# A change to a kernel

A Trainium2 kernel in Tile for eight cores. Each change is traced through the code before it is run; then its result is given, and at the end why.

## The reference

~~~python
import numpy as np
import jax
import jax.numpy as jnp
def _softmax(x, axis=-1):
    return jax.nn.softmax(x, axis=axis)
def _gelu(x):
    return jax.nn.gelu(x, approximate=True)
def _silu(x):
    return jax.nn.silu(x)
def _sigmoid(x):
    return jax.nn.sigmoid(x)
def _layernorm(x, axis=-1, eps=1e-05):
    m = jnp.mean(x, axis=axis, keepdims=True)
    v = jnp.var(x, axis=axis, keepdims=True)
    return (x - m) / jnp.sqrt(v + eps)
def _scatter_add(tgt, idx, src, axis=0):
    return tgt.at[idx].add(src)
def _segment_sum(src, seg, n):
    return jax.ops.segment_sum(src, seg, n)
kernel_name = 'mk_xattn_ffn_d1_seqx_r4_8832a4'
def setup_float32(seed: int=0):
    np.random.seed(seed)
    _w = jnp.asarray
    def _rec_inputs():
        import jax
        import jax.numpy as jnp
        _rk = jax.random.key(0)
        x = -0.0002928 + 1 * jax.random.normal(jax.random.fold_in(_rk, 1), (16, 128, 256), jnp.float32)
        _lenS = 128 - jax.random.randint(jax.random.fold_in(_rk, 7), (16,), 0, max(1, 128 // 4) + 1, jnp.int32)
        _lenS2 = 128 - jax.random.randint(jax.random.fold_in(_rk, 8), (16,), 0, max(1, 128 // 4) + 1, jnp.int32)
        _ctx_1024P = jax.random.normal(jax.random.fold_in(_rk, 11), (16, 16, 256), jnp.float32)
        _ctx_1024c = jax.random.dirichlet(jax.random.fold_in(_rk, 511), 0.3 * jnp.ones((16,), jnp.float32), (16, 128))
        _ctx_1024t = jnp.einsum('bsk,bkd->bsd', _ctx_1024c, _ctx_1024P)
        _ctx_1024t = _ctx_1024t * jax.lax.rsqrt(jnp.mean(jnp.square(_ctx_1024t)) + 1e-12) * 0.953939
        ctx_1024 = -1.39393e-06 + 0.999914 * (_ctx_1024t + 0.3 * jax.random.normal(jax.random.fold_in(_rk, 611), (16, 128, 256), jnp.float32))
        return (x, ctx_1024)
    x, ctx_1024 = _rec_inputs()
    def _L0_xattn_setup():
        import jax, jax.numpy as jnp
        import numpy as np
        D_MODEL = 256
        H = 16
        D_K = D_MODEL // H
        key = jax.random.key(0)
        ks = jax.random.split(key, 11)
        B, S = (2, 512)
        scale = 1.0 / np.sqrt(D_MODEL)
        inp = {'q': jax.random.normal(ks[0], (B, S, D_MODEL), jnp.float32), 'k': jax.random.normal(ks[1], (B, S, D_MODEL), jnp.float32), 'v': jax.random.normal(ks[2], (B, S, D_MODEL), jnp.float32), 'w_q': jax.random.normal(ks[3], (D_MODEL, D_MODEL), jnp.float32) * scale, 'b_q': jnp.zeros((D_MODEL,), jnp.float32), 'w_k': jax.random.normal(ks[4], (D_MODEL, D_MODEL), jnp.float32) * scale, 'b_k': jnp.zeros((D_MODEL,), jnp.float32), 'w_v': jax.random.normal(ks[5], (D_MODEL, D_MODEL), jnp.float32) * scale, 'b_v': jnp.zeros((D_MODEL,), jnp.float32), 'w_o': jax.random.normal(ks[6], (D_MODEL, D_MODEL), jnp.float32) * scale, 'b_o': jnp.zeros((D_MODEL,), jnp.float32)}
        return inp
    _L0_xattn_all = _L0_xattn_setup()
    _L0_xattn_in = {k: v for k, v in _L0_xattn_all.items() if k in ('w_q', 'b_q', 'w_k', 'b_k', 'w_v', 'b_v', 'w_o', 'b_o')}
    del _L0_xattn_all
    def _L0_ffn_setup():
        import jax, jax.numpy as jnp
        import numpy as np
        import math
        BETA = 0.9
        THRESHOLD = 1.0
        NUM_STEPS = 5
        ALPHA = 2.0
        @jax.custom_vjp
        def spike_fn(u):
            return (u > 0).astype(u.dtype)
        def _spike_fwd(u):
            return (spike_fn(u), u)
        def _spike_bwd(u, g):
            s = jnp.pi / 2.0 * ALPHA * u
            return (g * (ALPHA / 2.0) / (1.0 + s * s),)
        spike_fn.defvjp(_spike_fwd, _spike_bwd)
        key = jax.random.key(0)
        k1, k2, k3 = jax.random.split(key, 3)
        n_embd = 256
        x = jax.random.normal(k1, (4, 512, n_embd), dtype=jnp.float32)
        W_fc = jax.random.normal(k2, (4 * n_embd, n_embd), dtype=jnp.float32) / math.sqrt(n_embd)
        W_proj = jax.random.normal(k3, (n_embd, 4 * n_embd), dtype=jnp.float32) / math.sqrt(4 * n_embd)
        return {'x': x, 'W_fc': W_fc, 'W_proj': W_proj}
    _L0_ffn_all = _L0_ffn_setup()
    _L0_ffn_in = {k: v for k, v in _L0_ffn_all.items() if k in ('W_fc', 'W_proj')}
    del _L0_ffn_all
    return {'x': x, 'ctx_1024': ctx_1024, 'L0_xattn_w_q': _L0_xattn_in['w_q'], 'L0_xattn_b_q': _L0_xattn_in['b_q'], 'L0_xattn_w_k': _L0_xattn_in['w_k'], 'L0_xattn_b_k': _L0_xattn_in['b_k'], 'L0_xattn_w_v': _L0_xattn_in['w_v'], 'L0_xattn_b_v': _L0_xattn_in['b_v'], 'L0_xattn_w_o': _L0_xattn_in['w_o'], 'L0_xattn_b_o': _L0_xattn_in['b_o'], 'L0_ffn_W_fc': _L0_ffn_in['W_fc'], 'L0_ffn_W_proj': _L0_ffn_in['W_proj']}
def reference_float32(x, ctx_1024, L0_xattn_w_q, L0_xattn_b_q, L0_xattn_w_k, L0_xattn_b_k, L0_xattn_w_v, L0_xattn_b_v, L0_xattn_w_o, L0_xattn_b_o, L0_ffn_W_fc, L0_ffn_W_proj):
    import jax
    import jax.numpy as jnp
    def _L0_xattn_ref(q, k, v, w_q, b_q, w_k, b_k, w_v, b_v, w_o, b_o):
        import jax, jax.numpy as jnp
        import numpy as np
        D_MODEL = 256
        H = 16
        D_K = D_MODEL // H
        B, S, _ = q.shape
        def proj(x, w, b):
            y = x @ w.T + b
            return y.reshape(B, S, H, D_K).transpose(0, 2, 1, 3)
        Q = proj(q, w_q, b_q)
        K = proj(k, w_k, b_k)
        V = proj(v, w_v, b_v)
        scores = jnp.einsum('bhsd,bhtd->bhst', Q, K) / jnp.sqrt(jnp.float32(D_K))
        attn = jax.nn.softmax(scores, axis=-1)
        out = jnp.einsum('bhst,bhtd->bhsd', attn, V)
        out = out.transpose(0, 2, 1, 3).reshape(B, S, H * D_K)
        return out @ w_o.T + b_o
    def _L0_ffn_ref(x, W_fc, W_proj):
        import jax, jax.numpy as jnp
        import numpy as np
        import math
        BETA = 0.9
        THRESHOLD = 1.0
        NUM_STEPS = 5
        ALPHA = 2.0
        @jax.custom_vjp
        def spike_fn(u):
            return (u > 0).astype(u.dtype)
        def _spike_fwd(u):
            return (spike_fn(u), u)
        def _spike_bwd(u, g):
            s = jnp.pi / 2.0 * ALPHA * u
            return (g * (ALPHA / 2.0) / (1.0 + s * s),)
        spike_fn.defvjp(_spike_fwd, _spike_bwd)
        h = jnp.square(jax.nn.relu(jnp.einsum('bsd,fd->bsf', x, W_fc)))
        y = jnp.einsum('bsf,df->bsd', h, W_proj)
        def step(mem, _):
            reset = jax.lax.stop_gradient(spike_fn(mem - THRESHOLD))
            mem_new = BETA * mem + y - reset * THRESHOLD
            spk = spike_fn(mem_new - THRESHOLD)
            return (mem_new, spk)
        mem0 = jnp.zeros_like(y)
        _, spks = jax.lax.scan(step, mem0, None, length=NUM_STEPS)
        return jnp.sum(spks, axis=0) / NUM_STEPS
    x = x + _L0_xattn_ref(_layernorm(x, axis=-1), ctx_1024, ctx_1024, L0_xattn_w_q, L0_xattn_b_q, L0_xattn_w_k, L0_xattn_b_k, L0_xattn_w_v, L0_xattn_b_v, L0_xattn_w_o, L0_xattn_b_o)
    x = x + _L0_ffn_ref(_layernorm(x, axis=-1), L0_ffn_W_fc, L0_ffn_W_proj)
    return x
_drawn_inputs = setup_float32
def setup_float32(seed=0):
    import zlib
    import numpy as np
    out = dict(_drawn_inputs(seed))
    spreads = {'L0_xattn_b_q': (0.0, 0.289),
     'L0_xattn_b_k': (0.0, 0.8),
     'L0_xattn_b_v': (0.0, 0.1),
     'L0_xattn_b_o': (0.0, 0.1)}
    factors = {}
    for name, (base, spread) in spreads.items():
        noise = np.random.default_rng([zlib.crc32(name.encode()), seed]).standard_normal(out[name].shape)
        drawn = base * np.exp(spread * noise) if base else spread * noise
        out[name] = jnp.asarray(drawn.astype(out[name].dtype))
    for name, factor in factors.items():
        out[name] = (out[name] * factor).astype(out[name].dtype)
    return out
def setup_inputs():
    return {k: jnp.asarray(v).astype(jnp.bfloat16) for k, v in setup_float32(0).items()}
def reference(**inputs):
    out = reference_float32(**{k: v.astype(jnp.float32) for k, v in inputs.items()})
    return jax.tree.map(lambda v: v.astype(jnp.bfloat16), out)
~~~

## The kernel

This version passes the check below.

~~~python
from contextlib import ExitStack
import concourse.tile as tile
from concourse import bass, mybir
from concourse.libnrt import (
    PhysicalAddress,
    get_dma_mask_from_physical,
    logical_to_physical_core_id,
)
CORES = 8
EPS = 1e-5
ALL = ("core_a", "core_b", "hbm")
def input_shard_spec():
    return {
        "x": (ALL, None, None), "ctx_1024": (ALL, None, None),
        "L0_ffn_W_fc": (ALL, None), "L0_ffn_W_proj": (None, ALL),
    }
def lif_thresholds(beta=0.9, steps=5):
    def count(y):
        mem, n = 0.0, 0
        for _ in range(steps):
            mem = beta * mem + y - (1.0 if mem > 1.0 else 0.0)
            n += mem > 1.0
        return n
    out = []
    for k in range(1, steps + 1):
        lo, hi = 0.0, 4.0
        for _ in range(80):
            mid = 0.5 * (lo + hi)
            lo, hi = (lo, mid) if count(mid) >= k else (mid, hi)
        out.append(lo)
    return out
def kernel(tc: tile.TileContext, ins: dict, outs: list) -> None:
    nc = tc.nc
    bf, f32, i32 = mybir.dt.bfloat16, mybir.dt.float32, mybir.dt.int32
    Alu, Act = mybir.AluOpType, mybir.ActivationFunctionType
    P, D, H, F, NB = 128, 256, 16, 1024, 2
    S5 = 5.0
    out = outs[0]
    with (
        tc.sbuf_pool(name="const", bufs=1) as cp,
        tc.sbuf_pool(name="work", bufs=2) as wp,
        tc.psum_pool(name="psum", bufs=1) as ps,
    ):
        ring, taken = list(range(8)), [0]
        def bank(shape, dt=f32, at=None):
            if at is None:
                at = ring.pop(0)
                ring.append(at)
            taken[0] += 1
            return ps.tile(shape, dt, name=f"s{taken[0]}", offset=2048 * at)
        def vcopy(dst, src):
            nc.vector.tensor_copy(dst, src)
        def acopy(dst, src):
            nc.scalar.copy(dst, src)
        def mm(dst, lhsT, rhs, start=True, stop=True, **kw):
            nc.tensor.matmul(dst, lhsT=lhsT, rhs=rhs, start=start, stop=stop, **kw)
        with tc.manual_schedule(), ExitStack() as ctx_stack:
            def load(name, ap, shape):
                t = cp.tile(shape, bf, name=name)
                nc.sync.dma_start(out=t[:], in_=ap)
                return t
            def wload(n):
                return load(n, ins["L0_xattn_" + n][:, :].rearrange("(c p) d -> p c d", p=P), [P, 2, D])
            x = load("x_sb", ins["x"][:, :, :].rearrange("b s d -> s b d"), [P, NB, D])
            ctx = load("ctx_sb", ins["ctx_1024"][:, :, :].rearrange("b s d -> s b d"), [P, NB, D])
            wk, wq = wload("w_k"), wload("w_q")
            wfc = load("wfc", ins["L0_ffn_W_fc"][:, :], [P, 1, D])
            wpr = load("wpr", ins["L0_ffn_W_proj"][:, :].rearrange("(c p) f -> p c f", p=P), [P, 2, P])
            wv, wo = wload("w_v"), wload("w_o")
            WS = (176, 80)
            CS = (slice(0, WS[0]), slice(WS[0], D))
            bqk = cp.tile([P, D], bf, name="bqk")
            bvo = cp.tile([P, D], bf, name="bvo")
            def bload(eng, t, i, n):
                eng.dma_start(out=t[i:i + 1, :], in_=ins["L0_xattn_" + n][:].unsqueeze(0))
            junk = cp.tile([P, D], bf, name="junk")
            nc.vector.memset(junk[:], 0.5)
            for t in (bqk, bvo):
                nc.vector.memset(t[:].bitcast(mybir.dt.uint32), 0)
            nc.vector.memset(bvo[32:33, CS[1]], 0.5)
            ident = cp.tile([P, P], bf, name="ident")
            nc.gpsimd.memset(ident[:], 1.0)
            nc.gpsimd.affine_select(
                out=ident[:], in_=ident[:], pattern=[[1, P]], compare_op=Alu.is_equal,
                fill=0.0, base=0, channel_multiplier=-1,
            )
            pidx = cp.tile([P, 1], i32, name="pidx")
            nc.gpsimd.iota(pidx[:], pattern=[[0, 1]], base=0, channel_multiplier=1)
            bload(nc.gpsimd, bqk, 0, "b_k")
            bload(nc.gpsimd, bqk, 1, "b_q")
            bload(nc.gpsimd, bvo, 0, "b_v")
            bload(nc.gpsimd, bvo, 1, "b_o")
            def warm(n, cols=D):
                wt = bank([P, D])
                for _ in range(n):
                    mm(wt[:, :cols], junk[:, :P], junk[:, :cols])
            warm(11)
            mhalf = cp.tile([P, 1], f32, name="mhalf")
            nc.vector.memset(mhalf[:], -0.5)
            V = cp.tile([P, NB, H, 17], bf, name="V")
            nc.vector.memset(V[:, :, :, 16:17], 1.0)
            pbit = cp.tile([P, 1], i32, name="pbit")
            nc.vector.tensor_scalar(pbit[:], pidx[:], 16, None, Alu.bitwise_and)
            mask = cp.tile([P, 2], f32, name="mask")
            nc.vector.tensor_scalar(mask[:, 1:2], pbit[:], 0.25 / 16, None, Alu.mult)
            nc.vector.tensor_scalar(mask[:, 0:1], mask[:, 1:2], -1.0, 0.25, Alu.mult, Alu.add)
            cen = cp.tile([P, 2, D], bf, name="cen")
            nc.vector.memset(cen[:], -1.0 / D)
            wmine = cp.tile([P, 4, P], bf, name="wmine")
            wall = cp.tile([P, CORES, 4 * P], bf, name="wall")
            every = [cp.tile([P, CORES - 1, D], bf, name=f"every{b}") for b in range(NB)]
            cc = ctx_stack.enter_context(tc.collective(
                replica_groups=[list(range(CORES))], shared_outs=[t[:] for t in (wall, *every)], sems=1 + NB))
            stats = cp.tile([P, NB, 6], f32, name="stats")
            mv = cp.tile([P, NB, 2], f32, name="mv")
            rstd = cp.tile([P, NB], f32, name="rstd")
            xn = cp.tile([P, NB, D], bf, name="xn")
            xc = cp.tile([P, NB, D], bf, name="xc")
            for b in range(NB):
                nc.vector.bn_stats(stats[:, b, :], x[:, b, :])
                nc.vector.bn_aggr(mv[:, b, :], stats[:, b, :])
                nc.vector.tensor_scalar(rstd[:, b:b + 1], mv[:, b, 1:2], EPS, None, Alu.add)
                nc.gpsimd.tensor_tensor(rstd[:, b:b + 1], rstd[:, b:b + 1], mhalf[:], Alu.pow)
            def norm_apply(b):
                nc.vector.tensor_scalar(
                    xn[:, b, :], x[:, b, :], mv[:, b, 0:1], rstd[:, b:b + 1], Alu.subtract, Alu.mult
                )
            def center(b):
                nc.gpsimd.tensor_tensor(
                    xc[:, b, :], x[:, b, :], mv[:, b, 0:1].to_broadcast([P, D]), Alu.subtract)
            def transposed(dst, src, rs, cs, copy, at=None):
                pt = bank([P, len(cs), len(rs), P], bf, at)
                for i, c in enumerate(cs):
                    for j, r in enumerate(rs):
                        nc.tensor.transpose(pt[:, i, j, :], src[:, r, c * P:(c + 1) * P], ident[:])
                to = dst[:, cs[0]:cs[-1] + 1, rs[0] * P:(rs[-1] + 1) * P]
                if copy is None:
                    return lambda eng: eng(to, pt[:].rearrange("p c r q -> p c (r q)"))
                copy(to, pt[:].rearrange("p c r q -> p c (r q)"))
            def sq(name):
                return cp.tile([P, 2, D], bf, name=name)
            ctxT, xnT, wkT, wqT, wvT, woT, woC = (
                sq(n) for n in ("ctxT", "xnT", "wkT", "wqT", "wvT", "woT", "woC"))
            K = cp.tile([P, 2, D], bf, name="K")
            Q = cp.tile([P, 2, 2, D], bf, name="Q")
            kept = {}
            def keep(name, b, shape, dt=bf):
                if (name, b) not in kept:
                    kept[name, b] = cp.tile(shape, dt, name=f"{name}{b}")
                return kept[name, b]
            def bsl(b):
                return slice(b * P, (b + 1) * P)
            def proj(pt, wT, actT, bias, b, c):
                mm(pt, bqk[:, c * P:(c + 1) * P], pick(bias), True, False)
                for k in range(2):
                    mm(pt, wT[:, k, c * P:(c + 1) * P], actT[:, k, bsl(b)], False, k == 1)
            def kproj(b, copy):
                kt = bank([P, 2, P])
                for c in range(2):
                    proj(kt[:, c, :], wkT, ctxT, 0, b, c)
                copy(K[:, :, bsl(b)], kt[:])
            def qproj(b, c, eng):
                qt = bank([P, P])
                proj(qt[:], wqT, xnT, 1, b, c)
                if eng == "v":
                    nc.vector.tensor_tensor(
                        Q[:, c, :, bsl(b)], qt[:].unsqueeze(1).to_broadcast([P, 2, P]),
                        mask[:].unsqueeze(2).to_broadcast([P, 2, P]), Alu.mult)
                else:
                    for i in range(2):
                        nc.scalar.mul(Q[:, c, i, bsl(b)], qt[:], mask[:, i:i + 1])
            def qproj_both(b):
                qt = bank([P, 2, P])
                for c in range(2):
                    proj(qt[:, c, :], wqT, xnT, 1, b, c)
                nc.vector.tensor_tensor(
                    Q[:, :, :, bsl(b)], qt[:].unsqueeze(2).to_broadcast([P, 2, 2, P]),
                    mask[:].unsqueeze(1).unsqueeze(3).to_broadcast([P, 2, 2, P]), Alu.mult)
            E = {}
            def scores(b, j):
                sc = bank([P, 2, 2, P])
                for c in range(2):
                    mm(sc[:, c, :, :], K[32 * j:32 * j + 32, c, bsl(b)], Q[32 * j:32 * j + 32, c, :, bsl(b)],
                       tile_position=(32 * j, 0))
                e = cp.tile([P, 2, 2, P], bf, name=f"e{b}{j}")
                nc.scalar.activation(e[:], sc[:], Act.Exp)
                E[b, j] = e
            def values():
                vt = bank([P, NB, D])
                for b in range(NB):
                    mm(vt[:, b, :], pick(0), bvo[:], True, False)
                    for k in range(2):
                        mm(vt[:, b, :], ctxT[:, k, bsl(b)], wvT[:, k, :], False, k == 1)
                nc.vector.tensor_scalar(
                    V[:, :, :, 0:16], vt[:].rearrange("p b (h e) -> p b h e", e=16), S5, None, Alu.mult)
            def pick(i, n=P, of=ident):
                return of[:, i:i + 1].to_broadcast([P, n])
            theta = cp.tile([P, 5], f32, name="theta")
            theta_eps = cp.tile([P, 5], f32, name="theta_eps")
            for k, th in enumerate(lif_thresholds()):
                nc.gpsimd.memset(theta[:, k:k + 1], th)
                nc.gpsimd.memset(theta_eps[:, k:k + 1], th * EPS * S5 * S5)
            identh = cp.tile([P, P], bf, name="identh")
            nc.gpsimd.tensor_scalar(identh[:], ident[:], 0.5, None, Alu.mult)
            ident5 = cp.tile([P, P], bf, name="ident5")
            nc.gpsimd.tensor_scalar(ident5[:], ident[:], S5, None, Alu.mult)
            sel = cp.tile([P, 1], bf, name="sel")
            heads = cp.tile([P, 2, 8], bf, name="heads")
            K_SCALE, NORM_LIMIT = 1.0 / 64, 8.0
            for i, scale in enumerate((K_SCALE, 1.0)):
                nc.gpsimd.memset(heads[:, i, :], scale)
            for base, step, sign in ((0, 16, -1), (15, 16, 1)):
                nc.gpsimd.affine_select(
                    out=heads[:], in_=heads[:], pattern=[[0, 2], [sign * step, 8]], compare_op=Alu.is_ge,
                    fill=0.0, base=base, channel_multiplier=-sign,
                )
            ones = cp.tile([P, 1], bf, name="ones")
            nc.gpsimd.memset(ones[:], 1.0)
            mean_w = cp.tile([P, 1], bf, name="mean_w")
            nc.gpsimd.memset(mean_w[:], 1.0 / D)
            transposed(ctxT, ctx, (0, 1), (0, 1), acopy)
            transposed(wkT, wk, (0, 1), (0, 1), acopy)
            norm_apply(0)
            transposed(wqT, wq, (0, 1), (0, 1), vcopy)
            transposed(xnT, xn, (0,), (0, 1), vcopy)
            norm_apply(1)
            for c in range(2):
                nc.gpsimd.tensor_scalar(cen[:, c, c * P:(c + 1) * P], ident[:], -1.0 / D, None, Alu.add)
            kproj(0, acopy)
            browc = cp.tile([P, D], bf, name="browc")
            bsum = cp.tile([P, 1], f32, name="bsum")
            bmean = cp.tile([P, 1], f32, name="bmean")
            nc.vector.reduce_sum(bsum[:], bvo[:], axis=mybir.AxisListType.X)
            nc.gpsimd.tensor_scalar(bmean[:], bsum[:], 1.0 / D, None, Alu.mult)
            qproj(0, 0, "v")
            qproj(0, 1, "a")
            transposed(xnT, xn, (1,), (0, 1), vcopy)
            kproj(1, acopy)
            wmt = bank([P, 4, P], bf)
            for k in range(2):
                nc.tensor.transpose(wmt[:, k, :], wfc[:, 0, k * P:(k + 1) * P], ident[:])
                nc.tensor.transpose(wmt[:, 2 + k, :], wpr[:, k, :], ident[:])
            vcopy(wmine[:], wmt[:])
            transposed(wvT, wv, (0, 1), (0, 1), acopy)
            inc = cc.remote_dma_broadcast_einops(
                wall[:], wmine[:].rearrange("p k f -> p (k f)"), remote_sem=cc.sems[0], repeat="R p f -> S p R f")
            cc.wait_inc(cc.sems[0], inc, acquire=[wall[:]])
            center(0)
            center(1)
            nc.gpsimd.tensor_tensor(browc[:], bvo[:], bmean[:].to_broadcast([P, D]), Alu.subtract)
            nc.gpsimd.tensor_tensor(sel[:], ident5[:, 1:2], ident5[:, 32:33], Alu.add)
            bo_pick = sel[:].to_broadcast([P, P])
            sqk = cp.tile([P, 2, D], bf, name="sqk")
            sqq = cp.tile([P, 2, 2, D], bf, name="sqq")
            norms = bank([P, 2, 2, NB, 8])
            def square_q(b):
                nc.vector.tensor_tensor(sqq[:, :, :, bsl(b)], Q[:, :, :, bsl(b)], Q[:, :, :, bsl(b)], Alu.mult)
            def norms_k():
                for c in range(2):
                    for b in range(NB):
                        mm(norms[:, 0, c, b, :], sqk[:, c, bsl(b)], heads[:, 0, :])
            def norms_q(b):
                for c in range(2):
                    for i in range(2):
                        mm(norms[:, 1, c, b, :], sqq[:, c, i, bsl(b)], heads[:, 1, :], i == 0, i == 1)
            square_q(0)
            nc.vector.tensor_tensor(sqk[:], K[:], K[:], Alu.mult)
            for j in range(4):
                scores(0, j)
            qproj_both(1)
            square_q(1)
            values()
            wct = bank([P, 2, D])
            for k in range(2):
                for r in range(2):
                    mm(wct[:, k, :], wo[:, r, k * P:(k + 1) * P], cen[:, r, :], r == 0, r == 1)
            vcopy(woC[:], wct[:])
            scores(1, 0)
            scores(1, 1)
            norms_k()
            norms_q(0)
            norms_q(1)
            within = cp.tile([P, 64], bf, name="within")
            counts = cp.tile([P, 1], bf, name="counts")
            count = cp.tile([1, 1], i32, name="count")
            nc.vector.tensor_scalar(
                within[:], norms[:].rearrange("p a c b h -> p (a c b h)"), NORM_LIMIT, 0.0, Alu.is_le, Alu.add,
                accum_out=counts[:])
            count_ps = bank([1, 1])
            def safe_scores(b):
                for j in range(4):
                    sc = bank([P, 2, 2, P])
                    for c in range(2):
                        for i in range(2):
                            mm(sc[:, c, i, :], Q[32 * j:32 * j + 32, c, i, bsl(b)], K[32 * j:32 * j + 32, c, bsl(b)],
                               tile_position=(32 * j, 0))
                    top = wp.tile([P, 2, 2], f32, name="top")
                    nc.vector.reduce_max(top[:], sc[:], axis=mybir.AxisListType.X)
                    less = wp.tile([P, 2, 2, P], f32, name="less")
                    nc.vector.tensor_tensor(
                        less[:], sc[:], top[:].unsqueeze(3).to_broadcast([P, 2, 2, P]), Alu.subtract)
                    eb = wp.tile([P, 2, 2, P], bf, name="eb")
                    nc.scalar.activation(eb[:], less[:], Act.Exp)
                    et = bank([P, 2, 2, P], bf)
                    for c in range(2):
                        for i in range(2):
                            nc.tensor.transpose(et[:, c, i, :], eb[:, c, i, :], ident[:])
                    vcopy(E[b, j][:], et[:])
            fin = cp.tile([P, NB, D], bf, name="fin")
            atts, attTs, xcps, x2cs, x2s = {}, {}, {}, {}, {}
            rs, h2s, yss, inds = {}, {}, {}, {}
            def attend(b, half):
                    if half == 0:
                        atts[b] = keep("att", b, [P, 2, 2, 4, 16])
                    att = atts[b]
                    at = bank([P, 2, 4, 17])
                    for jj in range(2):
                        j = 2 * half + jj
                        for c in range(2):
                            for i in range(2):
                                mm(at[:, c, 2 * jj + i, :], E[b, j][:, c, i, :], V[:, b, 8 * c + 2 * j + i, :])
                    rec = wp.tile([P, 2, 4], f32, name="rec")
                    nc.vector.reciprocal(rec[:], at[:, :, :, 16])
                    nc.vector.tensor_tensor(
                        att[:, :, half], at[:, :, :, 0:16], rec[:].unsqueeze(3).to_broadcast([P, 2, 4, 16]), Alu.mult)
            def attend_T(b, copy):
                atp = bank([P, 2, P], bf)
                attf = atts[b][:].rearrange("p c n h e -> p (c n h e)")
                for k in range(2):
                    nc.tensor.transpose(atp[:, k, :], attf[:, k * P:(k + 1) * P], ident[:])
                attT = keep("attT", b, [P, 2, P])
                copy(attT[:], atp[:])
                attTs[b] = attT
            def center2_start(b):
                xcps[b] = [bank([P, P]) for _ in range(2)]
                for c in range(2):
                    cs = slice(c * P, (c + 1) * P)
                    mm(xcps[b][c][:], browc[:, cs], pick(1, of=ident5), True, False)
                    mm(xcps[b][c][:], xc[:, b, cs], ident5[:], False, False)
            def center2(b, copies):
                x2c = wp.tile([P, 2, P], bf, name="x2c")
                for c in range(2):
                    for k in range(2):
                        mm(xcps[b][c][:], woC[:, k, c * P:(c + 1) * P], attTs[b][:, k, :], False, k == 1)
                    copies[c](x2c[:, c, :], xcps[b][c][:])
                x2cs[b] = x2c
            def variance(b):
                sqr = wp.tile([P, 2, P], bf, name="sqr")
                nc.gpsimd.tensor_tensor(sqr[:], x2cs[b][:], x2cs[b][:], Alu.mult)
                vb = bank([P, 1])
                for c in range(2):
                    mm(vb[:], sqr[:, c, :], mean_w[:], c == 0, c == 1)
                thr = wp.tile([P, 5], f32, name="thr")
                nthr = wp.tile([P, 5], f32, name="nthr")
                nc.vector.scalar_tensor_tensor(thr[:], theta[:], vb[:], theta_eps[:], Alu.mult, Alu.add)
                nc.vector.tensor_scalar(nthr[:], thr[:], -1.0, None, Alu.mult)
                return thr, nthr
            def residual(b):
                x2s[b] = bank([P, D], at=(5, 2)[b])
                mm(x2s[b][:], bo_pick, bvo[:], True, False)
                mm(x2s[b][:], ident5[:], x[:, b, :], False, False)
                for k in range(2):
                    mm(x2s[b][:], attTs[b][:, k, :], woT[:, k, :], False, False)
            hidden_units = ((0, 3), (3, 6), (6, 8))
            def hidden(b, n, eng):
                lo, hi = hidden_units[n]
                if n == 0:
                    rs[b] = wp.tile([P, 8, P], bf, name="r")
                    h2s[b] = wp.tile([P, 8, P], bf, name="h2")
                hp = bank([P, hi - lo, P])
                for f in range(lo, hi):
                    for k in range(2):
                        mm(hp[:, f - lo, :], wall[:, f, k * P:(k + 1) * P], x2cs[b][:, k, :], k == 0, k == 1)
                if eng == "v":
                    nc.vector.tensor_scalar(rs[b][:, lo:hi, :], hp[:], 0.0, None, Alu.max)
                else:
                    nc.scalar.activation(rs[b][:, lo:hi, :], hp[:], Act.Relu)
            def square(b, n):
                lo, hi = hidden_units[n]
                nc.vector.tensor_tensor(h2s[b][:, lo:hi, :], rs[b][:, lo:hi, :], rs[b][:, lo:hi, :], Alu.mult)
            def drive(b, c):
                y = bank([P, WS[c]])
                for f in range(8):
                    mm(y[:], h2s[b][:, f, :], wall[:, f, 2 * P + CS[c].start:2 * P + CS[c].stop], f == 0, f == 7)
                yss[b, c] = y
            def spikes(b, c, thr, nthr):
                ind = inds[b, c] = wp.tile([P, 5, WS[c]], bf, name=f"ind{c}")
                if c == 0:
                    shape = [P, 5, WS[0]]
                    nc.vector.tensor_tensor(
                        ind[:], yss[b, 0][:].unsqueeze(1).to_broadcast(shape),
                        thr[:].unsqueeze(2).to_broadcast(shape), Alu.is_gt)
                else:
                    for k in range(5):
                        nc.scalar.activation(ind[:, k, :], yss[b, 1][:], Act.Sign, bias=nthr[:, k:k + 1])
            def finish(b, eng):
                for n, m in enumerate((ident, identh)):
                    for k in range(5):
                        mm(x2s[b][:, CS[n]], m[:], inds[b, n][:, k, :], False, n == 1 and k == 4)
                if eng == "v":
                    nc.vector.tensor_scalar(fin[:, b, :], x2s[b][:], 0.2, None, Alu.mult)
                else:
                    nc.scalar.activation(fin[:, b, :], x2s[b][:], Act.Copy, scale=0.2)
            attend(0, 0)
            attend(0, 1)
            scores(1, 2)
            scores(1, 3)
            mm(count_ps[:], counts[:], ones[:])
            vcopy(count[:], count_ps[:])
            for at in (2, 5):
                ring.remove(at)
            evacuate = transposed(woT, wo, (0, 1), (0, 1), None, at=2)
            warm(3)
            attend_T(0, vcopy)
            engines = [mybir.EngineType.PE, mybir.EngineType.Activation, mybir.EngineType.DVE]
            n_within = nc.values_load(count[:], engines=engines)
            with tc.If(n_within != 64 * P, preferred_fallthrough_block=False):
                for b in range(NB):
                    safe_scores(b)
                attend(0, 0)
                attend(0, 1)
                attend_T(0, vcopy)
            center2_start(0)
            center2(0, (acopy, acopy))
            attend(1, 0)
            evacuate(acopy)
            attend(1, 1)
            hidden(0, 0, "a")
            hidden(0, 1, "v")
            attend_T(1, vcopy)
            hidden(0, 2, "a")
            square(0, 0)
            center2_start(1)
            residual(0)
            square(0, 1)
            square(0, 2)
            center2(1, (acopy, acopy))
            t0 = variance(0)
            drive(0, 0)
            spikes(0, 0, *t0)
            hidden(1, 0, "a")
            hidden(1, 1, "a")
            hidden(1, 2, "a")
            drive(0, 1)
            for n in range(3):
                square(1, n)
            t1 = variance(1)
            spikes(0, 1, *t0)
            drive(1, 0)
            drive(1, 1)
            spikes(1, 0, *t1)
            spikes(1, 1, *t1)
            finish(0, "v")
            residual(1)
            finish(1, "a")
            dst = out[:, :, :].rearrange("(r b) s d -> s b r d", b=NB)
            for arm in tc.SwitchCoreId([mybir.EngineType.Pool, mybir.EngineType.SP], n=128):
                rank = arm.logical % CORES
                node = arm.logical - rank
                to = PhysicalAddress.from_phys(logical_to_physical_core_id(node))
                if rank == 0:
                    cc.wait_entry_barrier(synchronizes=[e[:] for e in every])
                    total = 0
                    for r in range(1, CORES):
                        frm = logical_to_physical_core_id(node + r)
                        total += bin(get_dma_mask_from_physical(frm, to.phys)).count("1")
                for b in range(NB):
                    if rank:
                        cc.remote_dma(
                            every[b][:, rank - 1, :], fin[:, b, :], remote_sem=cc.sems[1 + b],
                            pid=to.pnc, routing_id=to.rid,
                            dma_engine_mask=get_dma_mask_from_physical(arm.pa.phys, to.phys),
                        )
                    else:
                        nc.sync.dma_start(out=dst[:, b, 0, :], in_=fin[:, b, :])
                        cc.wait_inc(cc.sems[1 + b], total, acquire=[every[b][:]])
                        nc.sync.dma_start(out=dst[:, b, 1:, :], in_=every[b][:])
~~~

## The check

Each version is built for the chip and then run in the instruction-level simulator with its race detector on. The run must end, and the outputs must be finite and agree with the reference within bounds. A version can fail by a data race, a semaphore race, a deadlock, NaN or inf, wrong values, a read of memory that it has not written, or a refusal by the build. The simulator fills memory that was never written with NaN and refuses most reads of bytes that still belong to an earlier tile. Tile gives a tile its slot at its first write; tiles of one tag take their slots in the order in which the code first writes them, while other ready work may be reordered; a deadlock over slots is found when the kernel is built. The race detector takes semaphore waits and drains, with what follows from them, as order. Queue order serves between TensorE's matmuls and transposes, except in the row-tile case below; on another engine it does not order a compute instruction's write after an earlier compute instruction's read, whatever the distance. It also counts as data races, when nothing orders them, two engines on one PSUM bank and 32-partition quadrant, reads included; two matmuls from different row tiles of one tiling mode into one bank and quadrant; and two Pool instructions in which different Q7 cores both read or both write the same 16 partitions, the cores being counted from each operand's start partition. A wait on an engine's compute instruction covers its earlier compute instructions. Most reads of SBUF or PSUM bytes last written under another tensor's name are refused, padding included.

## Change 1, to the kernel above

~~~diff
--- before.py
+++ after.py
@@ -70,14 +70,14 @@
             WS = (176, 80)
             CS = (slice(0, WS[0]), slice(WS[0], D))
             bqk = cp.tile([P, D], bf, name="bqk")
-            bvo = cp.tile([P, D], bf, name="bvo")
+            bv = cp.tile([P, D], bf, name="bv")
+            bo = cp.tile([P, D], bf, name="bo")
             def bload(eng, t, i, n):
                 eng.dma_start(out=t[i:i + 1, :], in_=ins["L0_xattn_" + n][:].unsqueeze(0))
             junk = cp.tile([P, D], bf, name="junk")
             nc.vector.memset(junk[:], 0.5)
-            for t in (bqk, bvo):
+            for t in (bqk, bv):
                 nc.vector.memset(t[:].bitcast(mybir.dt.uint32), 0)
-            nc.vector.memset(bvo[32:33, CS[1]], 0.5)
             ident = cp.tile([P, P], bf, name="ident")
             nc.gpsimd.memset(ident[:], 1.0)
             nc.gpsimd.affine_select(
@@ -88,8 +88,8 @@
             nc.gpsimd.iota(pidx[:], pattern=[[0, 1]], base=0, channel_multiplier=1)
             bload(nc.gpsimd, bqk, 0, "b_k")
             bload(nc.gpsimd, bqk, 1, "b_q")
-            bload(nc.gpsimd, bvo, 0, "b_v")
-            bload(nc.gpsimd, bvo, 1, "b_o")
+            bload(nc.gpsimd, bv, 0, "b_v")
+            nc.gpsimd.dma_start(out=bo[:], in_=ins["L0_xattn_b_o"][:].unsqueeze(0).to_broadcast([P, D]))
             def warm(n, cols=D):
                 wt = bank([P, D])
                 for _ in range(n):
@@ -106,6 +106,12 @@
             nc.vector.tensor_scalar(mask[:, 0:1], mask[:, 1:2], -1.0, 0.25, Alu.mult, Alu.add)
             cen = cp.tile([P, 2, D], bf, name="cen")
             nc.vector.memset(cen[:], -1.0 / D)
+            for c in range(2):
+                nc.vector.tensor_scalar(cen[:, c, c * P:(c + 1) * P], ident[:], -1.0 / D, None, Alu.add)
+            identh = cp.tile([P, P], bf, name="identh")
+            nc.vector.tensor_scalar(identh[:], ident[:], 0.5, None, Alu.mult)
+            ident5 = cp.tile([P, P], bf, name="ident5")
+            nc.vector.tensor_scalar(ident5[:], ident[:], S5, None, Alu.mult)
             wmine = cp.tile([P, 4, P], bf, name="wmine")
             wall = cp.tile([P, CORES, 4 * P], bf, name="wall")
             every = [cp.tile([P, CORES - 1, D], bf, name=f"every{b}") for b in range(NB)]
@@ -125,9 +131,6 @@
                 nc.vector.tensor_scalar(
                     xn[:, b, :], x[:, b, :], mv[:, b, 0:1], rstd[:, b:b + 1], Alu.subtract, Alu.mult
                 )
-            def center(b):
-                nc.gpsimd.tensor_tensor(
-                    xc[:, b, :], x[:, b, :], mv[:, b, 0:1].to_broadcast([P, D]), Alu.subtract)
             def transposed(dst, src, rs, cs, copy, at=None):
                 pt = bank([P, len(cs), len(rs), P], bf, at)
                 for i, c in enumerate(cs):
@@ -188,32 +191,31 @@
             def values():
                 vt = bank([P, NB, D])
                 for b in range(NB):
-                    mm(vt[:, b, :], pick(0), bvo[:], True, False)
+                    mm(vt[:, b, :], pick(0), bv[:], True, False)
                     for k in range(2):
                         mm(vt[:, b, :], ctxT[:, k, bsl(b)], wvT[:, k, :], False, k == 1)
-                nc.vector.tensor_scalar(
-                    V[:, :, :, 0:16], vt[:].rearrange("p b (h e) -> p b h e", e=16), S5, None, Alu.mult)
-            def pick(i, n=P, of=ident):
-                return of[:, i:i + 1].to_broadcast([P, n])
+                def scaled(b):
+                    nc.vector.tensor_scalar(
+                        V[:, b, :, 0:16], vt[:, b, :].rearrange("p (h e) -> p h e", e=16), S5, None, Alu.mult)
+                return scaled
+            def pick(i):
+                return ident[:, i:i + 1].to_broadcast([P, P])
+            thetas = lif_thresholds()
             theta = cp.tile([P, 5], f32, name="theta")
             theta_eps = cp.tile([P, 5], f32, name="theta_eps")
-            for k, th in enumerate(lif_thresholds()):
+            for k, th in enumerate(thetas):
                 nc.gpsimd.memset(theta[:, k:k + 1], th)
                 nc.gpsimd.memset(theta_eps[:, k:k + 1], th * EPS * S5 * S5)
-            identh = cp.tile([P, P], bf, name="identh")
-            nc.gpsimd.tensor_scalar(identh[:], ident[:], 0.5, None, Alu.mult)
-            ident5 = cp.tile([P, P], bf, name="ident5")
-            nc.gpsimd.tensor_scalar(ident5[:], ident[:], S5, None, Alu.mult)
-            sel = cp.tile([P, 1], bf, name="sel")
             heads = cp.tile([P, 2, 8], bf, name="heads")
-            K_SCALE, NORM_LIMIT = 1.0 / 64, 8.0
-            for i, scale in enumerate((K_SCALE, 1.0)):
+            for i, scale in enumerate((1.0 / 64, 1.0)):
                 nc.gpsimd.memset(heads[:, i, :], scale)
             for base, step, sign in ((0, 16, -1), (15, 16, 1)):
                 nc.gpsimd.affine_select(
                     out=heads[:], in_=heads[:], pattern=[[0, 2], [sign * step, 8]], compare_op=Alu.is_ge,
                     fill=0.0, base=base, channel_multiplier=-sign,
                 )
+            lack = cp.tile([P, WS[1]], bf, name="lack")
+            nc.gpsimd.memset(lack[:], 2.5 / P)
             ones = cp.tile([P, 1], bf, name="ones")
             nc.gpsimd.memset(ones[:], 1.0)
             mean_w = cp.tile([P, 1], bf, name="mean_w")
@@ -224,14 +226,19 @@
             transposed(wqT, wq, (0, 1), (0, 1), vcopy)
             transposed(xnT, xn, (0,), (0, 1), vcopy)
             norm_apply(1)
-            for c in range(2):
-                nc.gpsimd.tensor_scalar(cen[:, c, c * P:(c + 1) * P], ident[:], -1.0 / D, None, Alu.add)
             kproj(0, acopy)
-            browc = cp.tile([P, D], bf, name="browc")
             bsum = cp.tile([P, 1], f32, name="bsum")
-            bmean = cp.tile([P, 1], f32, name="bmean")
-            nc.vector.reduce_sum(bsum[:], bvo[:], axis=mybir.AxisListType.X)
-            nc.gpsimd.tensor_scalar(bmean[:], bsum[:], 1.0 / D, None, Alu.mult)
+            mean = cp.tile([P, NB], f32, name="mean")
+            xb = cp.tile([P, NB, D], f32, name="xb")
+            nc.vector.reduce_sum(bsum[:], bo[:], axis=mybir.AxisListType.X)
+            def add_bias(b):
+                nc.gpsimd.tensor_tensor(xb[:, b, :], x[:, b, :], bo[:], Alu.add)
+            def center(b):
+                nc.gpsimd.tensor_tensor(
+                    xc[:, b, :], xb[:, b, :], mean[:, b:b + 1].to_broadcast([P, D]), Alu.subtract)
+            add_bias(0)
+            nc.gpsimd.tensor_scalar(bsum[:], bsum[:], 1.0 / D, None, Alu.mult)
+            nc.gpsimd.tensor_tensor(mean[:], mv[:, :, 0], bsum[:].to_broadcast([P, NB]), Alu.add)
             qproj(0, 0, "v")
             qproj(0, 1, "a")
             transposed(xnT, xn, (1,), (0, 1), vcopy)
@@ -246,40 +253,38 @@
                 wall[:], wmine[:].rearrange("p k f -> p (k f)"), remote_sem=cc.sems[0], repeat="R p f -> S p R f")
             cc.wait_inc(cc.sems[0], inc, acquire=[wall[:]])
             center(0)
+            add_bias(1)
             center(1)
-            nc.gpsimd.tensor_tensor(browc[:], bvo[:], bmean[:].to_broadcast([P, D]), Alu.subtract)
-            nc.gpsimd.tensor_tensor(sel[:], ident5[:, 1:2], ident5[:, 32:33], Alu.add)
-            bo_pick = sel[:].to_broadcast([P, P])
+            NORM_LIMIT = 8.0
             sqk = cp.tile([P, 2, D], bf, name="sqk")
-            sqq = cp.tile([P, 2, 2, D], bf, name="sqq")
-            norms = bank([P, 2, 2, NB, 8])
-            def square_q(b):
-                nc.vector.tensor_tensor(sqq[:, :, :, bsl(b)], Q[:, :, :, bsl(b)], Q[:, :, :, bsl(b)], Alu.mult)
-            def norms_k():
-                for c in range(2):
-                    for b in range(NB):
-                        mm(norms[:, 0, c, b, :], sqk[:, c, bsl(b)], heads[:, 0, :])
-            def norms_q(b):
-                for c in range(2):
-                    for i in range(2):
-                        mm(norms[:, 1, c, b, :], sqq[:, c, i, bsl(b)], heads[:, 1, :], i == 0, i == 1)
-            square_q(0)
+            sqq = cp.tile([P, NB, 2, 2, P], bf, name="sqq")
+            nc.vector.tensor_tensor(sqq[:, 0], Q[:, :, :, bsl(0)], Q[:, :, :, bsl(0)], Alu.mult)
             nc.vector.tensor_tensor(sqk[:], K[:], K[:], Alu.mult)
             for j in range(4):
                 scores(0, j)
-            qproj_both(1)
-            square_q(1)
-            values()
+            qt = bank([P, 2, P])
+            for c in range(2):
+                proj(qt[:, c, :], wqT, xnT, 1, 1, c)
+            nc.vector.tensor_tensor(
+                Q[:, :, :, bsl(1)], qt[:].unsqueeze(2).to_broadcast([P, 2, 2, P]),
+                mask[:].unsqueeze(1).unsqueeze(3).to_broadcast([P, 2, 2, P]), Alu.mult)
+            scale_values = values()
+            scale_values(0)
+            nc.vector.tensor_tensor(sqq[:, 1], Q[:, :, :, bsl(1)], Q[:, :, :, bsl(1)], Alu.mult)
+            scale_values(1)
             wct = bank([P, 2, D])
             for k in range(2):
                 for r in range(2):
                     mm(wct[:, k, :], wo[:, r, k * P:(k + 1) * P], cen[:, r, :], r == 0, r == 1)
-            vcopy(woC[:], wct[:])
+            acopy(woC[:], wct[:])
             scores(1, 0)
             scores(1, 1)
-            norms_k()
-            norms_q(0)
-            norms_q(1)
+            norms = bank([P, 2, 2, NB, 8])
+            for c in range(2):
+                for b in range(NB):
+                    mm(norms[:, 0, c, b, :], sqk[:, c, bsl(b)], heads[:, 0, :])
+                    for i in range(2):
+                        mm(norms[:, 1, c, b, :], sqq[:, b, c, i, :], heads[:, 1, :], i == 0, i == 1)
             within = cp.tile([P, 64], bf, name="within")
             counts = cp.tile([P, 1], bf, name="counts")
             count = cp.tile([1, 1], i32, name="count")
@@ -287,6 +292,8 @@
                 within[:], norms[:].rearrange("p a c b h -> p (a c b h)"), NORM_LIMIT, 0.0, Alu.is_le, Alu.add,
                 accum_out=counts[:])
             count_ps = bank([1, 1])
+            mm(count_ps[:], counts[:], ones[:])
+            vcopy(count[:], count_ps[:])
             def safe_scores(b):
                 for j in range(4):
                     sc = bank([P, 2, 2, P])
@@ -335,8 +342,7 @@
                 xcps[b] = [bank([P, P]) for _ in range(2)]
                 for c in range(2):
                     cs = slice(c * P, (c + 1) * P)
-                    mm(xcps[b][c][:], browc[:, cs], pick(1, of=ident5), True, False)
-                    mm(xcps[b][c][:], xc[:, b, cs], ident5[:], False, False)
+                    mm(xcps[b][c][:], xc[:, b, cs], ident5[:], True, False)
             def center2(b, copies):
                 x2c = wp.tile([P, 2, P], bf, name="x2c")
                 for c in range(2):
@@ -356,11 +362,10 @@
                 nc.vector.tensor_scalar(nthr[:], thr[:], -1.0, None, Alu.mult)
                 return thr, nthr
             def residual(b):
-                x2s[b] = bank([P, D], at=(5, 2)[b])
-                mm(x2s[b][:], bo_pick, bvo[:], True, False)
-                mm(x2s[b][:], ident5[:], x[:, b, :], False, False)
+                x2s[b] = bank([P, D], at=X2[b])
                 for k in range(2):
-                    mm(x2s[b][:], attTs[b][:, k, :], woT[:, k, :], False, False)
+                    mm(x2s[b][:], attTs[b][:, k, :], woT[:, k, :], k == 0, False)
+                mm(x2s[b][:, CS[1]], ones[:].to_broadcast([P, P]), lack[:], False, False)
             hidden_units = ((0, 3), (3, 6), (6, 8))
             def hidden(b, n, eng):
                 lo, hi = hidden_units[n]
@@ -378,14 +383,15 @@
             def square(b, n):
                 lo, hi = hidden_units[n]
                 nc.vector.tensor_tensor(h2s[b][:, lo:hi, :], rs[b][:, lo:hi, :], rs[b][:, lo:hi, :], Alu.mult)
-            def drive(b, c):
-                y = bank([P, WS[c]])
+            def drive(b, n):
+                y = bank([P, WS[n]])
                 for f in range(8):
-                    mm(y[:], h2s[b][:, f, :], wall[:, f, 2 * P + CS[c].start:2 * P + CS[c].stop], f == 0, f == 7)
-                yss[b, c] = y
-            def spikes(b, c, thr, nthr):
-                ind = inds[b, c] = wp.tile([P, 5, WS[c]], bf, name=f"ind{c}")
-                if c == 0:
+                    mm(y[:], h2s[b][:, f, :], wall[:, f, 2 * P + CS[n].start:2 * P + CS[n].stop], f == 0, f == 7)
+                yss[b, n] = y
+            def spikes(b, n, t):
+                thr, nthr = t
+                ind = inds[b, n] = wp.tile([P, 5, WS[n]], bf, name=f"ind{n}")
+                if n == 0:
                     shape = [P, 5, WS[0]]
                     nc.vector.tensor_tensor(
                         ind[:], yss[b, 0][:].unsqueeze(1).to_broadcast(shape),
@@ -393,25 +399,20 @@
                 else:
                     for k in range(5):
                         nc.scalar.activation(ind[:, k, :], yss[b, 1][:], Act.Sign, bias=nthr[:, k:k + 1])
-            def finish(b, eng):
-                for n, m in enumerate((ident, identh)):
-                    for k in range(5):
-                        mm(x2s[b][:, CS[n]], m[:], inds[b, n][:, k, :], False, n == 1 and k == 4)
-                if eng == "v":
-                    nc.vector.tensor_scalar(fin[:, b, :], x2s[b][:], 0.2, None, Alu.mult)
-                else:
-                    nc.scalar.activation(fin[:, b, :], x2s[b][:], Act.Copy, scale=0.2)
+            def add_spikes(b, n):
+                for k in range(5):
+                    mm(x2s[b][:, CS[n]], (ident, identh)[n][:], inds[b, n][:, k, :], False, n == 1 and k == 4)
+            def finish(b):
+                nc.vector.scalar_tensor_tensor(fin[:, b, :], x2s[b][:], 0.2, xb[:, b, :], Alu.mult, Alu.add)
+            X2 = (7, 4)
             attend(0, 0)
             attend(0, 1)
             scores(1, 2)
             scores(1, 3)
-            mm(count_ps[:], counts[:], ones[:])
-            vcopy(count[:], count_ps[:])
-            for at in (2, 5):
+            for at in X2:
                 ring.remove(at)
-            evacuate = transposed(woT, wo, (0, 1), (0, 1), None, at=2)
-            warm(3)
-            attend_T(0, vcopy)
+            evacuate = transposed(woT, wo, (0, 1), (0, 1), None, at=X2[1])
+            warm(2)
             engines = [mybir.EngineType.PE, mybir.EngineType.Activation, mybir.EngineType.DVE]
             n_within = nc.values_load(count[:], engines=engines)
             with tc.If(n_within != 64 * P, preferred_fallthrough_block=False):
@@ -419,40 +420,44 @@
                     safe_scores(b)
                 attend(0, 0)
                 attend(0, 1)
-                attend_T(0, vcopy)
+            attend_T(0, vcopy)
             center2_start(0)
-            center2(0, (acopy, acopy))
+            center2(0, (vcopy, vcopy))
+            evacuate(acopy)
             attend(1, 0)
-            evacuate(acopy)
             attend(1, 1)
             hidden(0, 0, "a")
             hidden(0, 1, "v")
-            attend_T(1, vcopy)
             hidden(0, 2, "a")
             square(0, 0)
+            square(0, 1)
+            attend_T(1, vcopy)
             center2_start(1)
             residual(0)
-            square(0, 1)
             square(0, 2)
             center2(1, (acopy, acopy))
             t0 = variance(0)
             drive(0, 0)
-            spikes(0, 0, *t0)
+            spikes(0, 0, t0)
+            drive(0, 1)
             hidden(1, 0, "a")
             hidden(1, 1, "a")
             hidden(1, 2, "a")
-            drive(0, 1)
+            spikes(0, 1, t0)
             for n in range(3):
                 square(1, n)
             t1 = variance(1)
-            spikes(0, 1, *t0)
+            add_spikes(0, 0)
+            add_spikes(0, 1)
+            finish(0)
+            residual(1)
             drive(1, 0)
+            spikes(1, 0, t1)
             drive(1, 1)
-            spikes(1, 0, *t1)
-            spikes(1, 1, *t1)
-            finish(0, "v")
-            residual(1)
-            finish(1, "a")
+            add_spikes(1, 0)
+            spikes(1, 1, t1)
+            add_spikes(1, 1)
+            finish(1)
             dst = out[:, :, :].rearrange("(r b) s d -> s b r d", b=NB)
             for arm in tc.SwitchCoreId([mybir.EngineType.Pool, mybir.EngineType.SP], n=128):
                 rank = arm.logical % CORES
~~~

### Trace

1. Hunks, in order.
   - `bvo` splits into `bv` (zeroed, row 0 loaded) and `bo` (a 128-partition broadcast DMA). The 0.5 row 32 goes.
   - `cen`, `identh` and `ident5` move from Pool to Vector, earlier.
   - `center` is redefined on new tiles `xb` f32 [128,2,256] and `mean` [128,2].
   - `values()` returns a per-batch scaler, `pick` loses `of`, `sel` and `browc` go, and `lack` [128,80] is new.
   - `sqq` is re-laid to [P,NB,2,2,P]. `norms` takes its bank later, and the count matmul moves up.
   - `center2_start` and `residual` lose bias matmuls, and `finish` adds `xb` on Vector.
   - Reserved banks become `X2 = (7, 4)`, `attend_T(0)` moves after the If, and the tail is reordered.

2. Stale names. Are `bvo`, `sel`, `browc`, `bmean` or `of=` still used? `values` reads `bv`, `reduce_sum` reads `bo`, `center2_start` opens with `xc`, and `residual` opens with `attTs`. The remaining `pick` calls are `pick(bias)` and `pick(0)`. `spikes(b, n, t)` unpacks a tuple and is called with `t0` and `t1`. No old name survives.

3. First writes of new tiles.
   - `bv`: a memset covers all 128 rows, then the DMA fills row 0. `pick(0)` is one only at row 0, so the product is b_v plus zeros.
   - `bo`: `bo[:]` is filled entirely by one DMA whose source repeats with step 0. The Trainium skill's DMA page allows a repeating source; only a destination must name each element once.
   - `lack` and `ones`: full memsets on Pool before the first matmul that reads them.
   - `xb`: `add_bias(0)` and `add_bias(1)` each precede the matching `center`, and both precede `finish`.
   - `mean`: both columns are written by one instruction from `mv[:, :, 0]`, after both `bn_aggr` calls.

4. Moved constants. `cen` is memset to -1/256 on Vector, then each diagonal block becomes `ident - 1/256`. `ident` comes from Pool's `affine_select`, earlier in the code. Could Vector and Pool wait on each other? Pool's bias DMAs wait for Vector memsets issued before `ident` is read, and `ident` waits for nothing on Vector. The waits run both ways, but each points to earlier code, so no cycle forms.

5. Arithmetic.
   - `xb` = x + b_o and `mean` = mean(x) + sum(b_o)/256, so `xc` is the centred x + b_o. `ident5` multiplies it by 5, matching V's factor 5, and `woC` supplies the centred projection.
   - `residual` holds 5·attn·Wo. In columns 176..255 it adds 128·(2.5/128) = 2.5.
   - Sign spikes times 0.5 over five steps give n − 2.5, plus 2.5 gives n. Columns 0..175 add 0/1 spikes directly.
   - `finish` forms 0.2·x2s + xb = x + b_o + attention + n/5. The old x and b_o matmuls are replaced exactly once.

6. Accumulation flags.
   - `residual`: `k == 0` starts over all 256 columns, so later partial-column matmuls without start add where the bits are set. `residual(0)` precedes `add_spikes(0, ·)`, and `residual(1)` precedes `add_spikes(1, ·)`.
   - `norms`: per (c,b), a K matmul with start, then Q i=0 with start, then i=1 without. No start falls between i=0 and i=1, so no partial sum is lost.
   - `xcps`: one bank per c, started by the `xc` matmul.

7. Ring by hand.
   - warm 0; ctxT 1, wkT 2, wqT 3, xnT 4, kproj 5, qproj 6 and 7, xnT 0, kproj 1, wmt 2, wvT 3.
   - scores(0,·) 4–7, qt 0, vt 1, wct 2, scores(1,0) 3, scores(1,1) 4, norms 5, count 6, attend(0,·) 7 and 0, scores(1,2) 1, scores(1,3) 2.
   - The ring is then 3,4,5,6,7,0,1,2; removing 7 and 4 leaves 3,5,6,0,1,2. woT sits in 4, warm in 3.
   - The If takes 16 + 2 = 18 slots, three whole turns, so 5 is next.
   - attend_T(0) 5, xcps 6 and 0, attend(1,·) 1 and 2, hidden(0,·) 3, 5, 6, attend_T(1) 0, xcps(1) 1 and 2, vb 3, drive(0,0) 5, drive(0,1) 6, hidden(1,·) 0, 1, 2, vb 3, drive(1,0) 5, drive(1,1) 6.

8. Does any reuse precede the old tile's last read in code order?
   - Bank 6: `spikes(0, 1, t0)` reads it before `drive(1, 1)`. Bank 5: `spikes(0, 0, t0)` precedes `drive(1, 0)`.
   - Bank 4: `evacuate(acopy)` precedes `residual(1)`. Bank 7: attend(0,0) is read by `nc.vector.tensor_tensor` before `residual(0)`.
   - Banks 1 and 2: `center2(1, ...)` copies before `hidden(1, 1)`.
   - Banks 5 and 6 inside the If: `within` and `vcopy(count)` come before it.
   
   Every tile is read out first, so the slot waits point backwards.

9. A shared bank with a partial read: `scale_values(0)` reads `vt[:, 0, :]` while the batch-1 matmuls write bytes 1024..2047 of the same bank. Those writes are issued inside `values()`, before the scaler. Tile orders any two engines on one bank of a tensor, so the read waits for them too, and no TensorE write to `vt` follows. The bank conflict does not arise.

10. The If. Its body uses TensorE, ScalarE and VectorE, the three in `engines`. `attend_T(0, vcopy)` now follows it and reads `att0`, whichever attend wrote last. `count` is written by `vcopy` well before `values_load`. `sqq[:, b, c, i, :]` matches the squares written as `sqq[:, 0]` and `sqq[:, 1]`, both [128,2,2,128], so the count keeps its meaning.

11. Operand legality. `finish` takes one PSUM tensor and one SBUF tensor on VectorE, within the skill's limit of one PSUM tensor input. The new Pool operations (`xb`, `mean`, `bsum`) touch only SBUF and start at partition 0, so each core keeps its own 16 partitions. Pool's read of `bsum` after Vector's reduction, and its in-place scaling, are dependences Tile tracks. The `lack` matmul is [128,128] × [128,80] into 80 columns.

12. Pool tags at bufs=2. `x2c`, `r`, `h2`, `sqr`, `thr`, `nthr`, `ind0` and `ind1` are each made twice, once per batch, so no slot is reused. `rec` rotates and is consumed inside each attend. `xb` adds 2 KiB per partition, a small growth.

13. Queue order in the tail. TensorE's `add_spikes(0, 1)` waits for ScalarE's signs, which wait for `drive(0, 1)`, earlier on TensorE. Vector's `finish(0)` follows `add_spikes(0, ·)` and precedes `spikes(1, 0)`, which waits for `drive(1, 0)`; that drive needs nothing from `finish(0)`. No cycle is formed.

14. Weighing. No fault was found in names, banks, flags or arithmetic. The riskiest new access is the half-bank read in `scale_values(0)`; it is closed by both matmul groups being issued in `values()` ahead of `return scaled`, with Tile's bank-level ordering. A pass is forecast, with some doubt left for builder checks on the broadcast load.

Verdict before the run: it passes the check (chance of passing: 87 in 100).

### Result

The version passed the check.

## Why change 1 passed

A near version gave wrong values:

~~~text
AssertionError: relative error 1.729318e-01 > 2e-2
assert 0.17293181140061997 < 0.02
~~~

From that version to this one (the hunks that bear on the fault; 3 others are left out):

~~~diff
--- before.py
+++ after.py
@@ -215,4 +215,6 @@
                     fill=0.0, base=base, channel_multiplier=-sign,
                 )
+            lack = cp.tile([P, WS[1]], bf, name="lack")
+            nc.gpsimd.memset(lack[:], 2.5 / P)
             ones = cp.tile([P, 1], bf, name="ones")
             nc.gpsimd.memset(ones[:], 1.0)
@@ -226,26 +228,16 @@
             norm_apply(1)
             kproj(0, acopy)
-            offset = cp.tile([P, D], f32, name="offset")
-            nc.gpsimd.memset(offset[:, CS[0]], 0.0)
-            nc.gpsimd.memset(offset[:, CS[1]], 0.1)
-            bo1 = cp.tile([P, D], f32, name="bo1")
             bsum = cp.tile([P, 1], f32, name="bsum")
             mean = cp.tile([P, NB], f32, name="mean")
             xb = cp.tile([P, NB, D], f32, name="xb")
-            nc.vector.scalar_tensor_tensor(
-                bo1[:], bo[:], 0.0, offset[:], Alu.add, Alu.add, accum_out=bsum[:])
-            nc.gpsimd.tensor_scalar(bsum[:], bsum[:], -0.1 * WS[1], 1.0 / D, Alu.add, Alu.mult)
+            nc.vector.reduce_sum(bsum[:], bo[:], axis=mybir.AxisListType.X)
+            def add_bias(b):
+                nc.gpsimd.tensor_tensor(xb[:, b, :], x[:, b, :], bo[:], Alu.add)
+            def center(b):
+                nc.gpsimd.tensor_tensor(
+                    xc[:, b, :], xb[:, b, :], mean[:, b:b + 1].to_broadcast([P, D]), Alu.subtract)
+            add_bias(0)
+            nc.gpsimd.tensor_scalar(bsum[:], bsum[:], 1.0 / D, None, Alu.mult)
             nc.gpsimd.tensor_tensor(mean[:], mv[:, :, 0], bsum[:].to_broadcast([P, NB]), Alu.add)
-            def add_bias(b):
-                nc.gpsimd.tensor_tensor(xb[:, b, :], x[:, b, :], bo1[:], Alu.add)
-            def center(b):
-                nc.gpsimd.tensor_tensor(xc[:, b, :], xb[:, b, :], off_mean[:, b, :], Alu.subtract)
-            off_mean = cp.tile([P, NB, D], f32, name="off_mean")
-            for b in range(NB):
-                nc.gpsimd.tensor_tensor(
-                    off_mean[:, b, :], offset[:], mean[:, b:b + 1].to_broadcast([P, D]), Alu.add)
-            add_bias(0)
-            center(0)
-            add_bias(1)
             qproj(0, 0, "v")
             qproj(0, 1, "a")
@@ -372,4 +366,5 @@
                 for k in range(2):
                     mm(x2s[b][:], attTs[b][:, k, :], woT[:, k, :], k == 0, False)
+                mm(x2s[b][:, CS[1]], ones[:].to_broadcast([P, P]), lack[:], False, False)
             hidden_units = ((0, 3), (3, 6), (6, 8))
             def hidden(b, n, eng):
~~~

ScalarE's spikes in columns 176..255 come from `Act.Sign`. Weighted by `identh`, five of them sum to n − 2.5, so those 80 columns lack 2.5 before the scale by 0.2, or 0.5 in the output. Change 1 removes the old supply (row 32 of `bvo` at 0.5, times 5 through `sel`). It is replaced by `nc.gpsimd.memset(lack[:], 2.5 / P)` and `mm(x2s[b][:, CS[1]], ones[:].to_broadcast([P, P]), lack[:], False, False)`: 128 · 2.5/128 = 2.5, and 0.2 · 2.5 = 0.5.

The near version has no such matmul. It puts the correction into `xb`, which `finish` adds after the scale, through `nc.gpsimd.memset(offset[:, CS[1]], 0.1)`. That gives n/5 − 0.5 + 0.1, so 80 of 256 columns are 0.4 too low. As an rms over all columns this is 0.4 · √(80/256) ≈ 0.224; if the check's relative error is a ratio of rms values, which is not printed, the reported 0.173 implies an output rms near 1.29, plausible for x of unit spread plus attention and spikes, though that rms is not run. The centring does not explain it: `off_mean` takes the same `offset` out again, and `-0.1 * WS[1]` takes it out of the sum. The deciding rule is arithmetic in the code; the message gives only the size.

On a chip. No chip run of this version is shown, and a pass in the simulator leaves that open.

The trace in hindsight. The forecast was right. Step 5 decided it: 128·(2.5/128) = 2.5 before the 0.2 scale, exactly the quantity that the near version gets wrong. Step 6 supports it: the start over all 256 columns precedes the 80-column add. Recounted, the ring of step 7, the 18 slots in the If, the half-bank at bytes 1024..2047 and the 2 KiB of `xb` all agree with the code. Step 14 ranked the half-bank read of `vt` as the riskiest access, while the near run shows the constant to be a live risk, already closed in step 5. The pass settles the remaining doubt about builder checks on the broadcast load of `bo`.

To carry over. When a change moves a constant correction across a final scale, recompute its value on the new side: here 2.5 before the factor 0.2 is 0.5 after it, and only in the columns whose spikes use Sign.
